# Sampling phase: output stores moved from the sync queue to the scalar queue, the scalar work reordered, and difference buffers released on an earlier count

A Trainium2 kernel in raw Bass, reviewed for correctness before it was run.

## The reference

~~~python
import numpy as np
import jax
import jax.numpy as jnp
def _softmax(x, axis=-1):
    return jax.nn.softmax(x, axis=axis)
def _gelu(x):
    return jax.nn.gelu(x, approximate=True)
def _silu(x):
    return jax.nn.silu(x)
def _sigmoid(x):
    return jax.nn.sigmoid(x)
def _layernorm(x, axis=-1, eps=1e-5):
    m = jnp.mean(x, axis=axis, keepdims=True)
    v = jnp.var(x, axis=axis, keepdims=True)
    return (x - m) / jnp.sqrt(v + eps)
def _scatter_add(tgt, idx, src, axis=0):
    return tgt.at[idx].add(src)
def _segment_sum(src, seg, n):
    return jax.ops.segment_sum(src, seg, n)
kernel_name = 'mk_conv_preact_d4_conv_nchw32_e1967a'
def setup_inputs(seed: int = 0):
    np.random.seed(seed)
    _w = jnp.asarray
    def _rec_inputs():
        import jax
        import jax.numpy as jnp
        _gk = jax.random.key(seed)
        x = -7.109e-05 + 0.9999 * jax.random.normal(jax.random.fold_in(_gk, 1), (16, 32, 256, 256), jnp.float32)
        return x
    x = _rec_inputs()
    def _L0_conv_setup():
        import jax, jax.numpy as jnp
        import numpy as np
        N_ROWS, N_COLS = (4, 4)
        EPS = 1e-05
        key = jax.random.key(seed)
        ks = jax.random.split(key, 4)
        x = jax.random.normal(ks[0], (32, 32, 256, 256), dtype=jnp.float32)
        gamma = jnp.ones((32,), dtype=jnp.float32)
        beta = jnp.zeros((32,), dtype=jnp.float32)
        prelu_a = jnp.full((1,), 0.25, dtype=jnp.float32)
        conv_w = jax.random.normal(ks[1], (32, 32, 3, 3), dtype=jnp.float32) * (1.0 / np.sqrt(32 * 9))
        conv_b = jax.random.normal(ks[2], (32,), dtype=jnp.float32) * 0.01
        return {'x': x, 'gamma': gamma, 'beta': beta, 'prelu_a': prelu_a, 'conv_w': conv_w, 'conv_b': conv_b}
    _L0_conv_all = _L0_conv_setup()
    _L0_conv_in = {k: v for k, v in _L0_conv_all.items() if k in ('gamma', 'beta', 'prelu_a', 'conv_w', 'conv_b', )}
    del _L0_conv_all
    def _L1_conv_setup():
        import jax, jax.numpy as jnp
        import numpy as np
        STRIDE = 1
        PADDING = 1
        key = jax.random.key(seed)
        k1, k2, k3 = jax.random.split(key, 3)
        x = jax.random.normal(k1, (8, 32, 512, 512), dtype=jnp.float32)
        W = jax.random.normal(k2, (32, 32, 3, 3), dtype=jnp.float32)
        b = jax.random.normal(k3, (32,), dtype=jnp.float32)
        return {'x': x, 'W': W, 'b': b}
    _L1_conv_all = _L1_conv_setup()
    _L1_conv_in = {k: v for k, v in _L1_conv_all.items() if k in ('W', 'b', )}
    del _L1_conv_all
    def _L2_conv_setup():
        import jax, jax.numpy as jnp
        import numpy as np
        PI = np.pi
        EPS_A = 0.0001
        def _frft_1d(x, a):
            a = jnp.clip(a, EPS_A, 2.0 - EPS_A)
            N = x.shape[-1]
            x = jnp.fft.ifftshift(x, axes=-1)
            alpha = a * PI / 2.0
            tan_a2 = jnp.tan(a * PI / 4.0)
            sin_a = jnp.sin(alpha)
            n = jnp.arange(N, dtype=jnp.float32) - N // 2
            c1 = jnp.exp(-1j * PI * n ** 2 * tan_a2 / N)
            c2 = jnp.exp(-1j * PI * n ** 2 / (N * sin_a))
            y = jnp.fft.ifft(jnp.fft.fft(x * c1, axis=-1) * c2, axis=-1)
            y = y * c1 / jnp.sqrt(jnp.abs(sin_a) + 1e-12)
            return jnp.fft.fftshift(y, axes=-1)
        def _frft2d(x, ax, ay):
            y = _frft_1d(x, ay)
            y = jnp.swapaxes(_frft_1d(jnp.swapaxes(y, -1, -2), ax), -1, -2)
            return y
        key = jax.random.key(seed)
        kx, = jax.random.split(key, 1)
        B, C, H, W = (4, 32, 256, 256)
        x = jax.random.normal(kx, (B, C, H, W), dtype=jnp.float32)
        alpha = jnp.float32(0.5)
        w = jnp.zeros((C, 2 * C), dtype=jnp.float32)
        w = w.at[jnp.arange(C), jnp.arange(C)].set(1.0)
        return {'x': x, 'alpha': alpha, 'w': w}
    _L2_conv_all = _L2_conv_setup()
    _L2_conv_in = {k: v for k, v in _L2_conv_all.items() if k in ('alpha', 'w', )}
    del _L2_conv_all
    def _L3_conv_setup():
        import jax, jax.numpy as jnp
        import numpy as np
        B, C, H, W, K = (16, 32, 256, 256, 3)
        OFFSET_RANGE_FACTOR = 1.0
        BN_EPS = 1e-05
        def _grid_sample_bilinear(img, grid):
            Bq, Cq, Hq, Wq = img.shape
            gx = (grid[..., 0] + 1.0) * 0.5 * (Wq - 1)
            gy = (grid[..., 1] + 1.0) * 0.5 * (Hq - 1)
            x0 = jnp.floor(gx)
            y0 = jnp.floor(gy)
            wx1 = gx - x0
            wy1 = gy - y0
            def corner(yi, xi, w):
                yc = jnp.clip(yi, 0, Hq - 1).astype(jnp.int32)
                xc = jnp.clip(xi, 0, Wq - 1).astype(jnp.int32)
                valid = (yi >= 0) & (yi <= Hq - 1) & (xi >= 0) & (xi <= Wq - 1)
                v = jax.vmap(lambda im, y, x: im[:, y, x])(img, yc, xc)
                return v * (w * valid.astype(img.dtype))[:, None, :, :]
            return corner(y0, x0, (1 - wy1) * (1 - wx1)) + corner(y0, x0 + 1, (1 - wy1) * wx1) + corner(y0 + 1, x0, wy1 * (1 - wx1)) + corner(y0 + 1, x0 + 1, wy1 * wx1)
        key = jax.random.key(seed)
        ks = jax.random.split(key, 5)
        s = lambda k, shp: jax.random.normal(k, shp, jnp.float32) * 0.1
        return dict(x=jax.random.normal(ks[0], (B, C, H, W), jnp.float32), proj_w=s(ks[1], (C, C, 1, 1)), proj_b=jnp.zeros((C,), jnp.float32), dw_w=s(ks[2], (C, 1, K, K)), dw_b=jnp.zeros((C,), jnp.float32), bn_g=jnp.ones((C,), jnp.float32), bn_b=jnp.zeros((C,), jnp.float32), off_w=s(ks[3], (2, C, 1, 1)))
    _L3_conv_all = _L3_conv_setup()
    _L3_conv_in = {k: v for k, v in _L3_conv_all.items() if k in ('proj_w', 'proj_b', 'dw_w', 'dw_b', 'bn_g', 'bn_b', 'off_w', )}
    del _L3_conv_all
    return {
        "x": x,
        "L0_conv_gamma": _L0_conv_in["gamma"],
        "L0_conv_beta": _L0_conv_in["beta"],
        "L0_conv_prelu_a": _L0_conv_in["prelu_a"],
        "L0_conv_conv_w": _L0_conv_in["conv_w"],
        "L0_conv_conv_b": _L0_conv_in["conv_b"],
        "L1_conv_W": _L1_conv_in["W"],
        "L1_conv_b": _L1_conv_in["b"],
        "L2_conv_alpha": _L2_conv_in["alpha"],
        "L2_conv_w": _L2_conv_in["w"],
        "L3_conv_proj_w": _L3_conv_in["proj_w"],
        "L3_conv_proj_b": _L3_conv_in["proj_b"],
        "L3_conv_dw_w": _L3_conv_in["dw_w"],
        "L3_conv_dw_b": _L3_conv_in["dw_b"],
        "L3_conv_bn_g": _L3_conv_in["bn_g"],
        "L3_conv_bn_b": _L3_conv_in["bn_b"],
        "L3_conv_off_w": _L3_conv_in["off_w"],
    }
def reference(x, L0_conv_gamma, L0_conv_beta, L0_conv_prelu_a, L0_conv_conv_w, L0_conv_conv_b, L1_conv_W, L1_conv_b, L2_conv_alpha, L2_conv_w, L3_conv_proj_w, L3_conv_proj_b, L3_conv_dw_w, L3_conv_dw_b, L3_conv_bn_g, L3_conv_bn_b, L3_conv_off_w):
    import jax
    import jax.numpy as jnp
    def _L0_conv_ref(x, gamma, beta, prelu_a, conv_w, conv_b):
        import jax, jax.numpy as jnp
        import numpy as np
        N_ROWS, N_COLS = (4, 4)
        EPS = 1e-05
        B, C, H, W = x.shape
        rh, rw = (H // N_ROWS, W // N_COLS)
        xr = x.reshape(B, C, N_ROWS, rh, N_COLS, rw)
        xr = xr.transpose(2, 4, 0, 1, 3, 5).reshape(N_ROWS * N_COLS, B, C, rh, rw)
        mean = xr.mean(axis=(1, 3, 4), keepdims=True)
        var = jnp.mean((xr - mean) ** 2, axis=(1, 3, 4), keepdims=True)
        g = gamma[None, None, :, None, None]
        b = beta[None, None, :, None, None]
        y = (xr - mean) * jax.lax.rsqrt(var + EPS) * g + b
        y = jnp.where(y > 0, y, prelu_a[0] * y)
        yb = y.reshape(N_ROWS * N_COLS * B, C, rh, rw)
        out = jax.lax.conv_general_dilated(yb, conv_w, window_strides=(1, 1), padding=((1, 1), (1, 1)), dimension_numbers=('NCHW', 'OIHW', 'NCHW'))
        out = out + conv_b[None, :, None, None]
        out = out.reshape(N_ROWS, N_COLS, B, C, rh, rw)
        out = out.transpose(2, 3, 0, 4, 1, 5).reshape(B, C, H, W)
        return out
    def _L1_conv_ref(x, W, b):
        import jax, jax.numpy as jnp
        import numpy as np
        STRIDE = 1
        PADDING = 1
        out = jax.lax.conv_general_dilated(x, W, window_strides=(STRIDE, STRIDE), padding=((PADDING, PADDING), (PADDING, PADDING)), dimension_numbers=('NCHW', 'OIHW', 'NCHW'))
        out = out + b[None, :, None, None]
        return out
    def _L2_conv_ref(x, alpha, w):
        import jax, jax.numpy as jnp
        import numpy as np
        PI = np.pi
        EPS_A = 0.0001
        def _frft_1d(x, a):
            a = jnp.clip(a, EPS_A, 2.0 - EPS_A)
            N = x.shape[-1]
            x = jnp.fft.ifftshift(x, axes=-1)
            alpha = a * PI / 2.0
            tan_a2 = jnp.tan(a * PI / 4.0)
            sin_a = jnp.sin(alpha)
            n = jnp.arange(N, dtype=jnp.float32) - N // 2
            c1 = jnp.exp(-1j * PI * n ** 2 * tan_a2 / N)
            c2 = jnp.exp(-1j * PI * n ** 2 / (N * sin_a))
            y = jnp.fft.ifft(jnp.fft.fft(x * c1, axis=-1) * c2, axis=-1)
            y = y * c1 / jnp.sqrt(jnp.abs(sin_a) + 1e-12)
            return jnp.fft.fftshift(y, axes=-1)
        def _frft2d(x, ax, ay):
            y = _frft_1d(x, ay)
            y = jnp.swapaxes(_frft_1d(jnp.swapaxes(y, -1, -2), ax), -1, -2)
            return y
        Xc = x.astype(jnp.complex64)
        Y = _frft2d(Xc, alpha, alpha)
        out = jnp.concatenate([jnp.abs(Y), jnp.angle(Y) / PI], axis=1)
        out = jnp.einsum('oc,bchw->bohw', w, out)
        return out.astype(x.dtype)
    def _L3_conv_ref(x, proj_w, proj_b, dw_w, dw_b, bn_g, bn_b, off_w):
        import jax, jax.numpy as jnp
        import numpy as np
        B, C, H, W, K = (16, 32, 256, 256, 3)
        OFFSET_RANGE_FACTOR = 1.0
        BN_EPS = 1e-05
        def _grid_sample_bilinear(img, grid):
            Bq, Cq, Hq, Wq = img.shape
            gx = (grid[..., 0] + 1.0) * 0.5 * (Wq - 1)
            gy = (grid[..., 1] + 1.0) * 0.5 * (Hq - 1)
            x0 = jnp.floor(gx)
            y0 = jnp.floor(gy)
            wx1 = gx - x0
            wy1 = gy - y0
            def corner(yi, xi, w):
                yc = jnp.clip(yi, 0, Hq - 1).astype(jnp.int32)
                xc = jnp.clip(xi, 0, Wq - 1).astype(jnp.int32)
                valid = (yi >= 0) & (yi <= Hq - 1) & (xi >= 0) & (xi <= Wq - 1)
                v = jax.vmap(lambda im, y, x: im[:, y, x])(img, yc, xc)
                return v * (w * valid.astype(img.dtype))[:, None, :, :]
            return corner(y0, x0, (1 - wy1) * (1 - wx1)) + corner(y0, x0 + 1, (1 - wy1) * wx1) + corner(y0 + 1, x0, wy1 * (1 - wx1)) + corner(y0 + 1, x0 + 1, wy1 * wx1)
        out = jnp.einsum('oi,bihw->bohw', proj_w[:, :, 0, 0], x) + proj_b[None, :, None, None]
        h = jax.lax.conv_general_dilated(out, dw_w, window_strides=(1, 1), padding=((1, 1), (1, 1)), feature_group_count=C, dimension_numbers=('NCHW', 'OIHW', 'NCHW'))
        h = h + dw_b[None, :, None, None]
        mean = h.mean(axis=(0, 2, 3))
        var = h.var(axis=(0, 2, 3))
        h = (h - mean[None, :, None, None]) * jax.lax.rsqrt(var + BN_EPS)[None, :, None, None]
        h = h * bn_g[None, :, None, None] + bn_b[None, :, None, None]
        h = jax.nn.gelu(h, approximate=False)
        offset = jnp.einsum('oc,bchw->bohw', off_w[:, :, 0, 0], h)
        Hk, Wk = (offset.shape[2], offset.shape[3])
        rng = jnp.array([1.0 / (Hk - 1.0), 1.0 / (Wk - 1.0)], jnp.float32)
        offset = jnp.tanh(offset) * rng[None, :, None, None] * OFFSET_RANGE_FACTOR
        offset = jnp.transpose(offset, (0, 2, 3, 1))
        ry = jnp.linspace(0.5, Hk - 0.5, Hk, dtype=jnp.float32) / (Hk - 1.0) * 2.0 - 1.0
        rx = jnp.linspace(0.5, Wk - 0.5, Wk, dtype=jnp.float32) / (Wk - 1.0) * 2.0 - 1.0
        ref = jnp.stack(jnp.meshgrid(ry, rx, indexing='ij'), axis=-1)
        pos = offset + ref[None]
        grid = pos[..., ::-1]
        return _grid_sample_bilinear(x, grid)
    def _gn(v, G=16, eps=1e-5):
        B_, C_, H_, W_ = v.shape
        g = v.reshape(B_, G, C_ // G, H_, W_)
        m = jnp.mean(g, axis=(2, 3, 4), keepdims=True)
        s = jnp.var(g, axis=(2, 3, 4), keepdims=True)
        return ((g - m) / jnp.sqrt(s + eps)).reshape(v.shape)
    def _ln_c(v, eps=1e-6):
        m = jnp.mean(v, axis=1, keepdims=True)
        s = jnp.var(v, axis=1, keepdims=True)
        return (v - m) / jnp.sqrt(s + eps)
    def _ln_t(v, eps=1e-5):
        m = jnp.mean(v, axis=-1, keepdims=True)
        s = jnp.var(v, axis=-1, keepdims=True)
        return (v - m) / jnp.sqrt(s + eps)
    def _to_tokens(v):
        B_, C_, H_, W_ = v.shape
        return v.reshape(B_, C_, H_ * W_).transpose(0, 2, 1)
    def _from_tokens(t, like):
        B_, C_, H_, W_ = like.shape
        return t.transpose(0, 2, 1).reshape(B_, C_, H_, W_)
    x = x + _L0_conv_ref(_gn(x), L0_conv_gamma, L0_conv_beta, L0_conv_prelu_a, L0_conv_conv_w, L0_conv_conv_b)
    x = x + _L1_conv_ref(_gn(x), L1_conv_W, L1_conv_b)
    x = x + _L2_conv_ref(_gn(x), L2_conv_alpha, L2_conv_w)
    x = x + _L3_conv_ref(_gn(x), L3_conv_proj_w, L3_conv_proj_b, L3_conv_dw_w, L3_conv_dw_b, L3_conv_bn_g, L3_conv_bn_b, L3_conv_off_w)
    return x
_drawn_inputs = setup_inputs
def setup_inputs(seed=0):
    import zlib
    import numpy as np
    out = dict(_drawn_inputs(seed))
    spreads = {'L0_conv_gamma': (1.0, 0.2),
     'L0_conv_beta': (0.0, 0.1),
     'L3_conv_proj_b': (0.0, 2.0),
     'L3_conv_dw_b': (0.0, 2.0),
     'L3_conv_bn_g': (1.0, 0.6),
     'L3_conv_bn_b': (0.0, 2.0)}
    factors = {'L0_conv_conv_b': 7.31,
     'L3_conv_proj_w': 4.348,
     'L3_conv_dw_w': 4.458,
     'L3_conv_off_w': 3.568}
    for name, (base, spread) in spreads.items():
        noise = np.random.default_rng([zlib.crc32(name.encode()), seed]).standard_normal(out[name].shape)
        drawn = base * np.exp(spread * noise) if base else spread * noise
        out[name] = jnp.asarray(drawn.astype(out[name].dtype))
    for name, factor in factors.items():
        out[name] = (out[name] * factor).astype(out[name].dtype)
    return out
~~~

## The kernel before

This version passed the check below.

Parts that the change does not touch are left out, as marked.

~~~python
from contextlib import ExitStack
import numpy as np
import concourse.bass as bass
from concourse import mybir
FP32 = mybir.dt.float32
BF16 = mybir.dt.bfloat16
FP16 = mybir.dt.float16
U32 = mybir.dt.uint32
U16 = mybir.dt.uint16
ALU = mybir.AluOpType
ACT = mybir.ActivationFunctionType
AX = mybir.AxisListType
C = 32
H = W = 256
R = 4
G = H // R
P = R * C
GS = 8
STRIPS = G // GS
PAIRS = STRIPS // 2
NT = 4
TC = 4
TW = W // TC
CI = 4
EPS = 1e-5
UP = 64.0
BIG = 12582912.0
# ... lines 28 to 35 left out
def build(nc, B, t):
    with ExitStack() as ctx:
        def sb(name, shape, dt=FP32):
            return ctx.enter_context(nc.sbuf_tensor(name, shape, dt))
# ... lines 40 to 47 left out
        for name, shape in (("x1", [B, P, G + 2, W]), ("x2", [R, B * C, G, W]), ("mag", [R, B * C, G, W]),
                            ("ang", [R, B * C, G, W]), ("x3", [B, P, G + 2, W]), ("h", [B, P, G, W])):
            dram[name] = nc.dram_tensor(name + "_dram", shape, FP32, kind="Internal").ap()
        keep = dict(cols=cols, gavg=gavg, cavg=cavg, scale=scale, bias=bias, mean=mean, stats=stats)
        keep["group_sems"] = [ctx.enter_context(nc.semaphore("group_" + name)) for name in
                              ("chain", "to_pe", "from_pe", "to_act", "from_act", "mean_ready", "rows_out")]
        keep["padded_turns"] = 0
        with ExitStack() as tiles:
            tile_scale = tiles.enter_context(nc.sbuf_tensor("tile_scale", [P, B, PAIRS * TC], FP32))
            tile_bias = tiles.enter_context(nc.sbuf_tensor("tile_bias", [P, B, PAIRS * TC], FP32))
# ... lines 58 to 67 left out
def x_stats(nc, B, t, keep, tile_scale, tile_bias):
    NTILE = PAIRS * TC
    with ExitStack() as ctx:
        sb = lambda name, shape: ctx.enter_context(nc.sbuf_tensor("xs_" + name, shape, FP32))
# ... lines 72 to 79 left out
        ps = ctx.enter_context(nc.psum_tensor("xs_ps", [P, 4, 512], FP32))
        sem = lambda name: ctx.enter_context(nc.semaphore("xs_" + name))
# ... lines 82 to 165 left out
        def _(pe):
            for n, (lhs, rhs, cnt) in enumerate(((keep["gavg"], small[:, 0, :], B), (keep["gavg"], small[:, 2, :], B),
                                                 (keep["cavg"], tl[:, 0, :], NTILE), (keep["cavg"], tl[:, 2, :], NTILE))):
                pe.wait_ge(to_pe, n + 1)
                nc.tensor.matmul(ps[:, n, 0:cnt], lhs[:, :], rhs, start=True, stop=True).then_inc(from_pe, 1)
        @block.scalar
        def _(act):
# ... lines 173 to 176 left out
def group_scalars(nc, B, keep, turn, padded):
    CHAIN = 6
    with ExitStack() as ctx:
        sb = lambda name, shape: ctx.enter_context(nc.sbuf_tensor(f"n{turn}_{name}", shape, FP32))
        a, b2, m0 = sb("a", [P, B]), sb("b2", [P, B]), sb("m0", [P, B])
        rows = sb("rows", [P, B, W])
        ps = ctx.enter_context(nc.psum_tensor(f"n{turn}_ps", [P, 2, 512], FP32))
# ... lines 184 to 209 left out
        def _(pe):
            pe.wait_ge(to_pe, 2 * turn + 1)
            nc.tensor.matmul(ps[:, 0, 0:B], keep["gavg"][:, :], m0[:, :], start=True, stop=True).then_inc(from_pe, 1)
            pe.wait_ge(to_pe, 2 * turn + 2)
            nc.tensor.matmul(ps[:, 1, 0:B], keep["gavg"][:, :], b2[:, :], start=True, stop=True).then_inc(from_pe, 1)
        @block.scalar
        def _(act):
# ... lines 217 to 225 left out
def conv_phase(nc, B, t, keep, tag, src, dst, weights, bias_col, tile_scale=None, tile_bias=None):
    tiled = tag == "l0"
    fused = tag == "l3"
    PW = TC * (TW + 2) if tiled else W + 2
    HALF = P // 2
    LB = 4
    BODIES = B * STRIPS // LB
    with ExitStack() as ctx:
        def sb(name, shape, dt=FP32):
            return ctx.enter_context(nc.sbuf_tensor(f"{tag}_{name}", shape, dt))
        def sem(name):
            return ctx.enter_context(nc.semaphore(f"{tag}_{name}"))
# ... lines 238 to 255 left out
        ps = ctx.enter_context(nc.psum_tensor(f"{tag}_ps", [P, 2, NT, 512], FP32))
# ... lines 257 to 268 left out
        LOAD_INC = 16 * 6
        STORE_INC = 16 * (R if tag == "l1" else 1)
        @block.sync
        def _(sp):
# ... lines 273 to 278 left out
            def load(b, g0, k):
                def rows(half, first, last, quarter, off):
                    n = last - first + 1
                    sp.dma_start(raw[k][first * C:(last + 1) * C, half, :, :],
# ... lines 283 to 289 left out
                rows(1, 2, 3, 2, 1)
            def store(b, g0, k):
                if tag == "l1":
                    for r in range(R):
                        o = dst[r, bass.ds(b * C, C), bass.ds(g0, GS), :].rearrange("c g w -> c (g w)")
                        sp.dma_start(o, res[k][r * C:(r + 1) * C, :]).then_inc(stored[k], 16)
                else:
                    o = (dst[bass.ds(b, 1), :, bass.ds(g0 + (0 if fused else 1), GS), :]
                         .rearrange("a p g w -> (a p) (g w)"))
                    sp.dma_start(o, res[k][:, :]).then_inc(stored[k], 16)
            for k in range(LB):
                load(0, k * GS, k)
            per = STRIPS // LB
            with sp.Fori(0, BODIES - 1) as m:
                b, g0 = sp.snap(m // per), sp.snap(m % per * (LB * GS))
                next_b, next_g0 = sp.snap((m + 1) // per), sp.snap((m + 1) % per * (LB * GS))
                for k in range(LB):
                    sp.wait_ge(res_ready[k % 2], (2 * m + (k // 2 + 1)) * NT + 1)
                    store(b, g0 + k * GS, k % 2)
                    load(next_b, next_g0 + k * GS, k)
            for k in range(LB):
                sp.wait_ge(res_ready[k % 2], (2 * (BODIES - 1) + k // 2 + 1) * NT + 1)
                store(B - 1, (STRIPS - LB + k) * GS, k % 2)
            for k in range(2):
                sp.wait_ge(stored[k], 2 * BODIES * STORE_INC + 1)
        def bodies(eng, strip):
            with eng.Fori(0, BODIES) as m:
# ... lines 317 to 319 left out
        def _(act):
            def strip(n, u, k, m):
# ... lines 322 to 335 left out
                else:
# ... lines 337 to 339 left out
                    nc.scalar.activation(pad[h][:, :, :, 1:W + 1].rearrange("p a g w -> p (a g) w"),
                                         raw[k][:, :, :, :].rearrange("p a g w -> p (a g) w"), ACT.Identity,
                                         bias=keep["bias"][:, bass.ds(b, 1)],
                                         scale=keep["scale"][:, bass.ds(b, 1)]).then_inc(pad_ready[h], 1)
            act.wait_ge(w_ready, 1)
            bodies(act, strip)
# ... lines 346 to 351 left out
        def _(pe):
            def strip(n, u, k, m):
                h = k % 2
                pe.wait_ge(pad_ready[h], u + 2)
                pe.wait_ge(res_ready[h], u * NT + 1)
                for j in range(NT):
                    if fused:
# ... lines 359 to 371 left out
        def _(dve):
# ... lines 373 to 409 left out
            def finish(n, u, k):
                h = k % 2
                dve.wait_ge(stored[h], u * STORE_INC + 1)
                for j in range(NT):
                    dve.wait_ge(tile_done[h], u * NT + (j + 2))
                    o = res[h][:, j * 512:(j + 1) * 512]
                    if fused:
                        ins = nc.vector.tensor_scalar(o, ps[:, h, j, :], keep["cols"][:, bias_col:bias_col + 1],
                                                      None, ALU.add)
                    else:
                        for half in range(2):
                            part = slice(half * HALF, (half + 1) * HALF)
                            ins = nc.vector.scalar_tensor_tensor(
                                o[part, :], ps[part, h, j, :], keep["cols"][part, bias_col:bias_col + 1],
                                raw[k][part, half, 2 * j:2 * j + 2, :].rearrange("p g w -> p (g w)"),
                                ALU.add, ALU.add)
                    ins.then_inc(res_ready[h], 1)
                dve.wait_ge(res_ready[h], (u + 1) * NT + 1)
                for j in range(NT):
                    ins = nc.vector.bn_stats(strip_stats[h][:, j, :], res[h][:, j * 512:(j + 1) * 512])
                ins.then_inc(stat_w[h], 1)
                dve.wait_ge(stat_w[h], u + 1)
                nc.vector.tensor_scalar(
                    all_stats[:, bass.ds(n, 1), :].rearrange("p n v -> p (n v)"),
                    strip_stats[h][:, :, :].rearrange("p n v -> p (n v)"), 1.0, None, ALU.mult).then_inc(stat_c, 1)
            def body(m, last):
                for k in range(LB):
                    if tiled and not (last and k == LB - 1):
                        combine(m * 2 + (k + 1) // 2, (k + 1) % 2)
                    finish(m * LB + k, m * 2 + k // 2, k)
            if tiled:
                combine(0, 0)
            with dve.Fori(0, BODIES - 1) as m:
                body(m, False)
            body(BODIES - 1, True)
            dve.wait_ge(stat_c, B * STRIPS)
            for b in range(B):
                nc.vector.bn_aggr(keep["stats"][:, b, :], all_stats[:, b * STRIPS:(b + 1) * STRIPS, :]
                                  .rearrange("p n v -> p (n v)"))
def mix_phase(nc, B, t, keep, x2, mag, ang, x3):
    with ExitStack() as ctx:
        sb = lambda name, shape: ctx.enter_context(nc.sbuf_tensor("mx_" + name, shape, FP32))
        sem = lambda name: ctx.enter_context(nc.semaphore("mx_" + name))
# ... lines 453 to 455 left out
        an = [sb(f"an{k}", [P, GS * W]) for k in range(2)]
        res = [sb(f"res{k}", [P, GS * W]) for k in range(2)]
        strip_stats = [sb(f"sst{k}", [P, NT, 6]) for k in range(2)]
        all_stats = sb("all_stats", [P, B * STRIPS, NT * 6])
        ps = ctx.enter_context(nc.psum_tensor("mx_ps", [P, 2, NT, 512], FP32))
        w_in, w_ready, stat_c, setup = sem("w_in"), sem("w_ready"), sem("stat_c"), sem("setup")
        loaded = [sem(f"loaded{k}") for k in range(2)]
        tile_done = [sem(f"tile_done{k}") for k in range(2)]
        res_ready = [sem(f"res_ready{k}") for k in range(2)]
        stored = [sem(f"stored{k}") for k in range(2)]
        stat_w = [sem(f"stat_w{k}") for k in range(2)]
        block = ctx.enter_context(nc.Block())
        @block.sync
        def _(sp):
            sp.dma_start(wmag[:, :], t["wmag"]).then_inc(w_in, 16)
            sp.dma_start(wang[:, :], t["wang"]).then_inc(w_in, 16)
            def load(b, g0, k):
                for buf, src in ((mg, mag), (an, ang), (raw, x2)):
                    for r in range(R):
                        o = src[r, bass.ds(b * C, C), bass.ds(g0, GS), :].rearrange("c g w -> c (g w)")
                        sp.dma_start(buf[k][r * C:(r + 1) * C, :], o).then_inc(loaded[k], 16)
            def store(b, g0, k):
                o = x3[bass.ds(b, 1), :, bass.ds(g0 + 1, GS), :].rearrange("a p g w -> (a p) (g w)")
                sp.dma_start(o, res[k][:, :]).then_inc(stored[k], 16)
            for k in range(2):
                load(0, k * GS, k)
            with sp.Fori(1, B * PAIRS) as m:
                b, g0 = sp.snap(m // PAIRS), sp.snap(m % PAIRS * (2 * GS))
                old_b, old_g0 = sp.snap((m - 1) // PAIRS), sp.snap((m - 1) % PAIRS * (2 * GS))
                for k in range(2):
                    sp.wait_ge(res_ready[k], m * NT + 1)
                    store(old_b, old_g0 + k * GS, k)
                    load(b, g0 + k * GS, k)
            for k in range(2):
                sp.wait_ge(res_ready[k], B * PAIRS * NT + 1)
                store(B - 1, (STRIPS - 2 + k) * GS, k)
                sp.wait_ge(stored[k], B * PAIRS * 16 + 1)
        @block.tensor
        def _(pe):
            pe.wait_ge(w_ready, 1)
            with pe.Fori(0, B * PAIRS) as m:
                for k in range(2):
                    pe.wait_ge(loaded[k], (m + 1) * (16 * 3 * R))
                    pe.wait_ge(res_ready[k], m * NT + 1)
                    for j in range(NT):
                        cs = slice(j * 512, (j + 1) * 512)
                        nc.tensor.matmul(ps[:, k, j, :], wmag[:, :], mg[k][:, cs], start=True, stop=False)
                        nc.tensor.matmul(ps[:, k, j, :], wang[:, :], an[k][:, cs], start=False, stop=True) \
                            .then_inc(tile_done[k], 1)
        @block.vector
        def _(dve):
# ... lines 507 to 509 left out
            for k in range(2):
                for x in (tile_done[k], res_ready[k], stored[k]):
                    dve.sem_inc(x, 1)
            dve.sem_inc(w_ready, 1)
            with dve.Fori(0, B * PAIRS) as m:
                for k in range(2):
                    dve.wait_ge(stored[k], m * 16 + 1)
                    for j in range(NT):
                        cs = slice(j * 512, (j + 1) * 512)
                        dve.wait_ge(tile_done[k], m * NT + (j + 2))
                        nc.vector.tensor_tensor(res[k][:, cs], ps[:, k, j, :], raw[k][:, cs], ALU.add) \
                            .then_inc(res_ready[k], 1)
                    dve.wait_ge(res_ready[k], (m + 1) * NT + 1)
                    for j in range(NT):
                        ins = nc.vector.bn_stats(strip_stats[k][:, j, :], res[k][:, j * 512:(j + 1) * 512])
                    ins.then_inc(stat_w[k], 1)
                    dve.wait_ge(stat_w[k], m + 1)
                    nc.vector.tensor_scalar(
                        all_stats[:, bass.ds(m * 2 + k, 1), :].rearrange("p n v -> p (n v)"),
                        strip_stats[k][:, :, :].rearrange("p n v -> p (n v)"), 1.0, None, ALU.mult).then_inc(stat_c, 1)
            dve.wait_ge(stat_c, B * STRIPS)
            for b in range(B):
                nc.vector.bn_aggr(keep["stats"][:, b, :], all_stats[:, b * STRIPS:(b + 1) * STRIPS, :]
                                  .rearrange("p n v -> p (n v)"))
def sample_phase(nc, B, t, keep, x3, h, out):
    with ExitStack() as ctx:
        sb = lambda name, shape: ctx.enter_context(nc.sbuf_tensor("sp_" + name, shape, FP32))
        sem = lambda name: ctx.enter_context(nc.semaphore("sp_" + name))
# ... lines 538 to 544 left out
        dx = [sb(f"dx{k}", [P, GS, W]) for k in range(2)]
        dxy = [sb(f"dxy{k}", [P, GS, W]) for k in range(2)]
        u = [sb(f"u{k}", [P, GS, W]) for k in range(2)]
        v = sb("v", [P, GS, W])
        res = [sb(f"res{k}", [P, GS, W]) for k in range(2)]
        half_scale, one_scale = sb("half_scale", [P, B]), sb("one_scale", [P, B])
        bn = sb("bn", [P, 8])
        bs = sb("bs", [P, B])
        ps = ctx.enter_context(nc.psum_tensor("sp_ps", [P, 2, 2, NT // 2, 512], FP32))
        act_passed = sem("act_passed")
        w_in, chain, to_pe, from_pe, to_act, from_act, bn_ready = (
            sem("w_in"), sem("chain"), sem("to_pe"), sem("from_pe"), sem("to_act"), sem("from_act"), sem("bn_ready"))
        h_loaded = [sem(f"h_loaded{k}") for k in range(2)]
        x_loaded = [sem(f"x_loaded{k}") for k in range(2)]
        gelu_done = [sem(f"gelu_done{k}") for k in range(2)]
        off_done, th_ready = sem("off_done"), sem("th_ready")
        edge_ready = [sem(f"edge_ready{k}") for k in range(2)]
        res_ready = [sem(f"res_ready{k}") for k in range(2)]
        stored = [sem(f"stored{k}") for k in range(2)]
        diff = [sem(f"diff{k}") for k in range(2)]
        base_ready, dve_step = sem("base_ready"), sem("dve_step")
        block = ctx.enter_context(nc.Block())
        @block.sync
        def _(sp):
            sp.dma_start(woff[:, :, :], t["woff"]).then_inc(w_in, 16)
            def load_h(b, s, k):
                g0 = s * (2 * GS) + k * GS
                sp.dma_start(hb[k][:, :], h[bass.ds(b, 1), :, bass.ds(g0, GS), :]
                             .rearrange("a p g w -> (a p) (g w)")).then_inc(h_loaded[k], 16)
            def load_x(b, s, k):
                g0 = s * (2 * GS) + k * GS
                at = lambda parts, off: (x3[bass.ds(b, 1), parts, bass.ds(g0 + off, GS), :]
                                         .rearrange("a p g w -> (a p) g w"))
                sp.dma_start(x0[k][:, :, 0:W], at(slice(0, P), 1)).then_inc(x_loaded[k], 16)
                sp.dma_start(x1[k][0:P - C, :, 0:W], at(slice(C, P), 1)).then_inc(x_loaded[k], 16)
                sp.dma_start(x1[k][P - C:P, :, 0:W], at(slice(0, C), 2)).then_inc(x_loaded[k], 16)
            def store(n, k):
                sp.dma_start(out[bass.ds(n, 1), :, :].rearrange("n p v -> (n p) v"),
                             res[k][:, :, :].rearrange("p g w -> p (g w)")).then_inc(stored[k], 16)
            for k in range(2):
                load_h(0, 0, k)
                load_x(0, 0, k)
            with sp.Fori(1, B * PAIRS) as m:
                b, s, n = sp.snap(m // PAIRS), sp.snap(m % PAIRS), sp.snap(m * 2)
                for k in range(2):
                    sp.wait_ge(off_done, n * 2 + (2 * k - 2))
                    load_h(b, s, k)
                    sp.wait_ge(diff[k], m * 3)
                    sp.wait_ge(base_ready, n + (k - 1))
                    load_x(b, s, k)
                    sp.wait_ge(res_ready[k], m + 1)
                    store(n + (k - 2), k)
            for k in range(2):
                sp.wait_ge(res_ready[k], B * PAIRS + 1)
                store(B * STRIPS - 2 + k, k)
                sp.wait_ge(stored[k], B * PAIRS * 16 + 1)
        @block.gpsimd
        def _(pool):
            with pool.Fori(0, B * PAIRS) as m:
                for k in range(2):
                    pool.wait_ge(x_loaded[k], (m + 1) * 48)
                    pool.wait_ge(edge_ready[k], m + 1)
                    pool.wait_ge(res_ready[k], m + 1)
                    nc.gpsimd.tensor_tensor(dy[k][:, :, :], x1[k][:, :, :], x0[k][:, :, :], ALU.subtract) \
                        .then_inc(diff[k], 1)
                    nc.gpsimd.tensor_tensor(dx[k][:, :, :], x0[k][:, :, 1:W + 1], x0[k][:, :, 0:W], ALU.subtract) \
                        .then_inc(diff[k], 1)
                    pool.wait_ge(diff[k], m * 3 + 1)
                    nc.gpsimd.tensor_tensor(dxy[k][:, :, :], dy[k][:, :, 1:W + 1], dy[k][:, :, 0:W], ALU.subtract) \
                        .then_inc(diff[k], 1)
        @block.scalar
        def _(act):
            act.wait_ge(to_act, 1)
            nc.scalar.activation(bn[:, 4:5], bn[:, 4:5], ACT.Sqrt).then_inc(from_act, 1)
            act.wait_ge(bn_ready, 1)
            def prepare(m, k):
                b = act.snap(m // PAIRS) if not isinstance(m, int) else m // PAIRS
                act.wait_ge(h_loaded[k], (m + 1) * 16)
                nc.scalar.activation(hb[k][:, :], hb[k][:, :], ACT.Gelu, bias=bn[:, 6:7], scale=bn[:, 5:6]) \
                    .then_inc(gelu_done[k], 1)
                act.wait_ge(x_loaded[k], (m + 1) * 48)
                act.wait_ge(res_ready[k], m + 1)
                act.sem_inc(act_passed, 1)
                for tile in (x0, x1):
                    ins = nc.scalar.activation(tile[k][:, :, W:W + 1], tile[k][:, :, 0:1], ACT.Identity,
                                               bias=keep["mean"][:, bass.ds(b, 1)], scale=0.0)
                ins.then_inc(edge_ready[k], 1)
                nc.scalar.activation(base[k][:, :, :], x0[k][:, :, 0:W], ACT.Identity,
                                     bias=keep["bias"][:, bass.ds(b, 1)],
                                     scale=one_scale[:, bass.ds(b, 1)]).then_inc(base_ready, 1)
            def offsets(m, k):
                for half in range(2):
                    act.wait_ge(off_done, m * 4 + (2 * k + half + 1))
                    nc.scalar.activation(
                        th[k][:, :, half * (GS // 2):(half + 1) * (GS // 2), :].rearrange("p a g w -> p a (g w)"),
                        ps[:, half, :, :, :].rearrange("p a j n -> p a (j n)"), ACT.Tanh).then_inc(th_ready, 1)
            prepare(0, 0)
            with act.Fori(0, B * PAIRS - 1) as m:
                prepare(m, 1)
                offsets(m, 0)
                prepare(m + 1, 0)
                offsets(m, 1)
            prepare(B * PAIRS - 1, 1)
            offsets(B * PAIRS - 1, 0)
            offsets(B * PAIRS - 1, 1)
        @block.tensor
        def _(pe):
            pe.wait_ge(to_pe, 1)
            nc.tensor.matmul(ps[:, 0, 0, 0, 0:1], keep["cavg"][:, :], bn[:, 0:1], start=True, stop=True).then_inc(from_pe, 1)
            pe.wait_ge(to_pe, 2)
            nc.tensor.matmul(ps[:, 0, 1, 0, 0:1], keep["cavg"][:, :], bn[:, 2:3], start=True, stop=True).then_inc(from_pe, 1)
            pe.wait_ge(bn_ready, 1)
            pe.wait_ge(w_in, 16)
            with pe.Fori(0, B * PAIRS) as m:
                for k in range(2):
                    pe.wait_ge(gelu_done[k], m + 1)
                    for half in range(2):
                        pe.wait_ge(th_ready, m * 4 + (2 * k + half + 1))
                        for a in range(2):
                            for j in range(NT // 2):
                                at = (half * (NT // 2) + j) * 512
                                ins = nc.tensor.matmul(ps[:, half, a, j, :], woff[:, a, :], hb[k][:, at:at + 512],
                                                       start=True, stop=True)
                        ins.then_inc(off_done, 1)
        @block.vector
        def _(dve):
            link = Chain(dve, chain)
            mu, var = keep["stats"][:, :, 0], keep["stats"][:, :, 1]
            link(nc.vector.reduce_sum(bn[:, 1:2], mu, axis=AX.X))
            nc.vector.tensor_scalar(bn[:, 0:1], bn[:, 1:2], 1.0 / B, None, ALU.mult).then_inc(to_pe, 1)
            dve.wait_ge(from_pe, 1)
            link(nc.vector.tensor_copy(bn[:, 3:4], ps[:, 0, 0, 0, 0:1]))
            link(nc.vector.tensor_scalar(bs[:, :], mu, bn[:, 3:4], None, ALU.subtract))
            link(nc.vector.tensor_tensor(bs[:, :], bs[:, :], bs[:, :], ALU.mult))
            link(nc.vector.tensor_tensor(bs[:, :], bs[:, :], var, ALU.add))
            link(nc.vector.reduce_sum(bn[:, 1:2], bs[:, :], axis=AX.X))
            nc.vector.tensor_scalar(bn[:, 2:3], bn[:, 1:2], 1.0 / B, None, ALU.mult).then_inc(to_pe, 1)
            dve.wait_ge(from_pe, 2)
            nc.vector.tensor_scalar(bn[:, 4:5], ps[:, 0, 1, 0, 0:1], EPS, None, ALU.add).then_inc(to_act, 1)
            dve.wait_ge(from_act, 1)
            link(nc.vector.reciprocal(bn[:, 7:8], bn[:, 4:5]))
            link(nc.vector.tensor_scalar(bn[:, 5:6], bn[:, 7:8], keep["cols"][:, COL_BNG:COL_BNG + 1], None, ALU.mult))
            link(nc.vector.tensor_tensor(bn[:, 7:8], bn[:, 3:4], bn[:, 5:6], ALU.mult))
            link(nc.vector.tensor_tensor(bn[:, 6:7], keep["cols"][:, COL_BNB:COL_BNB + 1], bn[:, 7:8], ALU.subtract))
            link(nc.vector.tensor_scalar(half_scale[:, :], keep["scale"][:, :], 0.5, None, ALU.mult))
            link(nc.vector.tensor_scalar(one_scale[:, :], keep["scale"][:, :], 1.0, None, ALU.add))
            for k in range(2):
                for x in (stored[k], res_ready[k]):
                    dve.sem_inc(x, 1)
            dve.sem_inc(th_ready, 2)
            dve.sem_inc(bn_ready, 1)
            with dve.Fori(0, B * PAIRS) as m:
                b, s = dve.snap(m // PAIRS), dve.snap(m % PAIRS)
                for k in range(2):
                    n = m * 2 + k
                    ty, tx = th[k][:, 0, :, :], th[k][:, 1, :, :]
                    dve.wait_ge(diff[k], (m + 1) * 3)
                    dve.wait_ge(th_ready, n * 2 + 4)
                    nc.vector.scalar_tensor_tensor(u[k][:, :, :], ty, 1.0, dxy[k][:, :, :], ALU.add, ALU.mult) \
                        .then_inc(dve_step, 1)
                    nc.vector.scalar_tensor_tensor(v[:, :, :], ty, 1.0, dy[k][:, :, 0:W], ALU.add, ALU.mult) \
                        .then_inc(dve_step, 1)
                    dve.wait_ge(dve_step, n * 5 + 1)
                    nc.vector.scalar_tensor_tensor(u[k][:, :, :], u[k][:, :, :], 0.5, dx[k][:, :, :], ALU.mult, ALU.add) \
                        .then_inc(dve_step, 1)
                    dve.wait_ge(dve_step, n * 5 + 3)
                    nc.vector.scalar_tensor_tensor(u[k][:, :, :], tx, 1.0, u[k][:, :, :], ALU.add, ALU.mult) \
                        .then_inc(dve_step, 1)
                    dve.wait_ge(dve_step, n * 5 + 4)
                    nc.vector.tensor_tensor(u[k][:, :, :], u[k][:, :, :], v[:, :, :], ALU.add).then_inc(dve_step, 1)
                    dve.wait_ge(dve_step, n * 5 + 5)
                    dve.wait_ge(base_ready, n + 1)
                    dve.wait_ge(stored[k], m * 16 + 1)
                    nc.vector.scalar_tensor_tensor(
                        res[k][:, :, :], u[k][:, :, :], half_scale[:, bass.ds(b, 1)], base[k][:, :, :],
                        ALU.mult, ALU.add).then_inc(res_ready[k], 1)
def fourier_phase(nc, B, t, keep, x2, mag, ang):
    NG = B * C // CI
    K2 = 2 * W
    NPH = 2 * W + 6
    with ExitStack() as ctx:
        def sb(name, shape, dt=FP32):
            return ctx.enter_context(nc.sbuf_tensor("ft_" + name, shape, dt))
        def sem(name):
            return ctx.enter_context(nc.semaphore("ft_" + name))
        row_m = sb("row_m", [P, 2, 2, 2, W], FP16)
        col_m = sb("col_m", [P, 2, 2, 3, W], FP16)
        img_scale, img_bias = sb("img_scale", [P, B * C]), sb("img_bias", [P, B * C])
        fourier_tables(nc, B, t, keep, row_m, col_m, img_scale, img_bias, NPH)
        raw = [sb(f"raw{k}", [P, 2, CI, W]) for k in range(2)]
        xf = sb("xf", [P, 2, CI, W])
        xh = [sb(f"xh{k}", [P, 2, CI, W], FP16) for k in range(2)]
        xl = [sb(f"xl{k}", [P, 2, CI, W], FP16) for k in range(2)]
        zh = [sb(f"zh{k}", [P, 2, K2], FP16) for k in range(2)]
        zl = [sb(f"zl{k}", [P, 2, K2], FP16) for k in range(2)]
        y = [sb(f"y{k}", [P, CI, 2, K2]) for k in range(2)]
        sq = sb("sq", [P, CI, 2, K2])
        d = sb("d", [P, CI * 2, W])
        e = sb("e", [P, CI * 2, W])
        f = sb("f", [P, CI * 2, W])
        turn = sb("turn", [P, CI * 2, W])
        flip = sb("flip", [P, CI * 2, W])
        mg = [sb(f"mg{k}", [P, CI, 2, W]) for k in range(2)]
        an = [sb(f"an{k}", [P, CI, 2, W]) for k in range(2)]
        ps_a = ctx.enter_context(nc.psum_tensor("ft_psa", [P, 2, 2, 512], FP32))
        ps_b = ctx.enter_context(nc.psum_tensor("ft_psb", [P, 2, 2, 512], FP32))
        loaded = [sem(f"loaded{k}") for k in range(2)]
        stored = [sem(f"stored{k}") for k in range(2)]
        xf_ready, xh_ready, xn_ready, a_done, zh_done, z_done, b_done, y_done = (
            sem("xf_ready"), sem("xh_ready"), sem("xn_ready"), sem("a_done"), sem("zh_done"), sem("z_done"),
# ... lines 755 to 760 left out
        def groups(eng, part):
            part(0, 0, 0, 0, False)
            part(1, 1, 0, 1, False)
            with eng.Fori(1, NG // 2 - 1) as v:
                part(v * 2, 0, v, 2, False)
                part(v * 2 + 1, 1, v, 2, False)
            part(NG - 2, 0, NG // 2 - 1, 2, False)
            part(NG - 1, 1, NG // 2 - 1, 2, True)
        @block.sync
        def _(sp):
            def load(c0, k):
                for r in range(R):
                    sp.dma_start(raw[k][64 * (r % 2):64 * (r % 2) + 64, r // 2, :, :],
                                 x2[r, bass.ds(c0, CI), :, :].rearrange("c g w -> g c w")).then_inc(loaded[k], 16)
            def store(c0, k):
                for buf, dst in ((mg, mag), (an, ang)):
                    for r in range(R):
                        sp.dma_start(dst[r, bass.ds(c0, CI), :, :].rearrange("c g w -> g c w"),
                                     buf[k][64 * (r % 2):64 * (r % 2) + 64, :, r // 2, :]).then_inc(stored[k], 16)
            load(0, 0)
            load(CI, 1)
            sp.wait_ge(xf_ready, 1)
            load(2 * CI, 0)
            with sp.Fori(0, NG // 2 - 2) as v:
                c0 = sp.snap(v * (2 * CI))
                sp.wait_ge(xf_ready, v * 2 + 2)
                load(c0 + 3 * CI, 1)
                sp.wait_ge(post_done, v * 2 + 3)
                store(c0, 0)
                sp.wait_ge(xf_ready, v * 2 + 3)
                load(c0 + 4 * CI, 0)
                sp.wait_ge(post_done, v * 2 + 4)
                store(c0 + CI, 1)
            sp.wait_ge(xf_ready, NG - 2)
            load((NG - 1) * CI, 1)
            for q in range(NG - 4, NG):
                sp.wait_ge(post_done, q + 3)
                store(q * CI, q % 2)
            for k in range(2):
                sp.wait_ge(stored[k], NG // 2 * (16 * 2 * R) + 1)
        @block.tensor
        def _(pe):
            def rows(k, i):
# ... lines 804 to 810 left out
                ins.then_inc(a_done, 1)
            def part(q, k, u, before, last):
                for i in range(CI):
                    n = q * CI + i
                    if not (last and i == CI - 1):
                        if i == CI - 1:
                            pe.wait_ge(xn_ready, q + 2)
                        pe.wait_ge(z_done, n + 1)
                        rows(k if i < CI - 1 else 1 - k, (i + 1) % CI)
                    pe.wait_ge(z_done, n + 2)
                    pe.wait_ge(y_done, n + 1)
# ... lines 822 to 841 left out
        @block.gpsimd
        def _(pool):
            with pool.Fori(0, NG // 2) as v:
                for k in range(2):
                    pool.wait_ge(xf_ready, v * 2 + (k + 1))
                    pool.sem_inc(pool_passed, 1)
                    nc.gpsimd.tensor_copy(xh[k][:, :, :, :], xf[:, :, :, :]).then_inc(xh_ready, 1)
                    pool.wait_ge(xh_ready, v * 2 + (k + 1))
                    nc.gpsimd.tensor_tensor(xl[k][:, :, :, :], xf[:, :, :, :], xh[k][:, :, :, :], ALU.subtract) \
                        .then_inc(xn_ready, 1)
        @block.scalar
        def _(act):
            act.sem_inc(y_done, 2)
            def take_z(n, i):
                act.wait_ge(a_done, n + 1)
# ... lines 857 to 873 left out
            def root(q, k, u):
                act.wait_ge(stored[k], u * (16 * 2 * R) + 1)
                act.wait_ge(sum_done, q + 2)
                nc.scalar.activation(flat(mg[k][:, :, :, :]), d[:, :, :], ACT.Sqrt).then_inc(mag_done, 1)
# ... lines 878 to 883 left out
            def arctan(q):
                act.wait_ge(ratio_done, q + 1)
                nc.scalar.activation(e[:, :, :], d[:, :, :], ACT.Arctan).then_inc(atan_done, 1)
            def part(q, k, u, before, last):
                p, pk, pu = q - 1, 1 - k, u - (1 - k)
                for i in range(CI):
# ... lines 890 to 913 left out
        def _(dve):
# ... lines 915 to 931 left out
            STEPS = 4
# ... lines 933 to 958 left out
            def angle(q, k, u):
                dve.wait_ge(stored[k], u * (16 * 2 * R) + 1)
                dve.wait_ge(atan_done, q + 1)
                nc.vector.scalar_tensor_tensor(flat(an[k][:, :, :, :]), e[:, :, :], -1.0 / np.pi, turn[:, :, :],
                                               ALU.mult, ALU.add).then_inc(post_done, 1)
            def part(q, k, u, before, last):
                p, pk, pu = q - 1, 1 - k, u - (1 - k)
                for i in range(CI):
# ... lines 967 to 991 left out
def fourier_tables(nc, B, t, keep, row_m, col_m, img_scale, img_bias, NPH):
    K2 = 2 * W
    with ExitStack() as ctx:
        sb = lambda name, shape: ctx.enter_context(nc.sbuf_tensor("fm_" + name, shape, FP32))
        sem = lambda name: ctx.enter_context(nc.semaphore("fm_" + name))
# ... lines 997 to 1009 left out
        ps = ctx.enter_context(nc.psum_tensor("fm_ps", [P, 8, 512], FP32))
# ... lines 1011 to 1118 left out
_COLS = ("L0_conv_gamma", "L0_conv_beta", "L0_conv_prelu_a", "L0_conv_conv_b", "L1_conv_b", "L3_conv_dw_b",
         "L3_conv_bn_g", "L3_conv_bn_b", "L2_conv_alpha")
HALF_ROWS = ((0, 1, -1, 2), (1, 4, 2, 3))
# ... lines 1122 to 1162 left out
def layout(inputs):
    x = np.asarray(inputs["x"])
    B = x.shape[0]
# ... lines 1166 to 1170 left out
    for n, name in enumerate(_COLS):
        v = np.asarray(inputs[name]).reshape(-1)
        cols[:, n] = np.tile(v, R) if v.size == C else v[0]
# ... lines 1174 to 1188 left out
    a["ind_p"] = np.broadcast_to(np.tile(pb, R), (P, P))
# ... lines 1190 to 1194 left out
def program(nc, arrays, B):
    t = {k: nc.dram_tensor("in_" + k, v.shape, mybir.dt.from_np(v.dtype), kind="ExternalInput").ap()
         for k, v in arrays.items()}
    t["out"] = nc.dram_tensor("out_0", [B * STRIPS, P, GS * W], FP32, kind="ExternalOutput").ap()
# ... lines 1199 to 1210 left out
~~~

## The change

The change lets the sampling phase prefetch further ahead. The sync engine now only issues loads. The scalar engine stores each finished strip in a new `turn_over` step, which also builds `base`, so the edge columns of the next strip no longer wait for the previous result. GpSimd refills `dy`, `dx` and `dxy` once the vector engine has finished its third step on the strip two back, counted on `dve_step`, which now starts at 10.

~~~diff
--- before.py
+++ after.py
@@ -577,35 +577,29 @@
                                          .rearrange("a p g w -> (a p) g w"))
                 sp.dma_start(x0[k][:, :, 0:W], at(slice(0, P), 1)).then_inc(x_loaded[k], 16)
                 sp.dma_start(x1[k][0:P - C, :, 0:W], at(slice(C, P), 1)).then_inc(x_loaded[k], 16)
                 sp.dma_start(x1[k][P - C:P, :, 0:W], at(slice(0, C), 2)).then_inc(x_loaded[k], 16)
-            def store(n, k):
-                sp.dma_start(out[bass.ds(n, 1), :, :].rearrange("n p v -> (n p) v"),
-                             res[k][:, :, :].rearrange("p g w -> p (g w)")).then_inc(stored[k], 16)
             for k in range(2):
                 load_h(0, 0, k)
                 load_x(0, 0, k)
             with sp.Fori(1, B * PAIRS) as m:
-                b, s, n = sp.snap(m // PAIRS), sp.snap(m % PAIRS), sp.snap(m * 2)
+                b, s = sp.snap(m // PAIRS), sp.snap(m % PAIRS)
+                counts = [(sp.snap(m * 4 + (2 * k - 2)), sp.snap(m * 3), sp.snap(m * 2 + (k - 1))) for k in range(2)]
                 for k in range(2):
-                    sp.wait_ge(off_done, n * 2 + (2 * k - 2))
+                    offsets, differences, bases = counts[k]
+                    sp.wait_ge(off_done, offsets)
                     load_h(b, s, k)
-                    sp.wait_ge(diff[k], m * 3)
-                    sp.wait_ge(base_ready, n + (k - 1))
+                    sp.wait_ge(diff[k], differences)
+                    sp.wait_ge(base_ready, bases)
                     load_x(b, s, k)
-                    sp.wait_ge(res_ready[k], m + 1)
-                    store(n + (k - 2), k)
-            for k in range(2):
-                sp.wait_ge(res_ready[k], B * PAIRS + 1)
-                store(B * STRIPS - 2 + k, k)
-                sp.wait_ge(stored[k], B * PAIRS * 16 + 1)
         @block.gpsimd
         def _(pool):
             with pool.Fori(0, B * PAIRS) as m:
                 for k in range(2):
+                    n = m * 2 + k
                     pool.wait_ge(x_loaded[k], (m + 1) * 48)
                     pool.wait_ge(edge_ready[k], m + 1)
-                    pool.wait_ge(res_ready[k], m + 1)
+                    pool.wait_ge(dve_step, n * 5 + 3)
                     nc.gpsimd.tensor_tensor(dy[k][:, :, :], x1[k][:, :, :], x0[k][:, :, :], ALU.subtract) \
                         .then_inc(diff[k], 1)
                     nc.gpsimd.tensor_tensor(dx[k][:, :, :], x0[k][:, :, 1:W + 1], x0[k][:, :, 0:W], ALU.subtract) \
                         .then_inc(diff[k], 1)
@@ -616,20 +610,29 @@
         def _(act):
             act.wait_ge(to_act, 1)
             nc.scalar.activation(bn[:, 4:5], bn[:, 4:5], ACT.Sqrt).then_inc(from_act, 1)
             act.wait_ge(bn_ready, 1)
+            sample = lambda m: m // PAIRS if isinstance(m, int) else act.snap(m // PAIRS)
             def prepare(m, k):
-                b = act.snap(m // PAIRS) if not isinstance(m, int) else m // PAIRS
+                b = sample(m)
                 act.wait_ge(h_loaded[k], (m + 1) * 16)
                 nc.scalar.activation(hb[k][:, :], hb[k][:, :], ACT.Gelu, bias=bn[:, 6:7], scale=bn[:, 5:6]) \
                     .then_inc(gelu_done[k], 1)
                 act.wait_ge(x_loaded[k], (m + 1) * 48)
-                act.wait_ge(res_ready[k], m + 1)
                 act.sem_inc(act_passed, 1)
                 for tile in (x0, x1):
                     ins = nc.scalar.activation(tile[k][:, :, W:W + 1], tile[k][:, :, 0:1], ACT.Identity,
                                                bias=keep["mean"][:, bass.ds(b, 1)], scale=0.0)
                 ins.then_inc(edge_ready[k], 1)
+            def store(n, k):
+                nc.scalar.dma_start(out[bass.ds(n, 1), :, :].rearrange("n p v -> (n p) v"),
+                                    res[k][:, :, :].rearrange("p g w -> p (g w)")).then_inc(stored[k], 16)
+            def turn_over(m, k, first=False):
+                b = sample(m)
+                act.wait_ge(res_ready[k], m + 1)
+                act.sem_inc(act_passed, 1)
+                if not first:
+                    store(m * 2 + (k - 2), k)
                 nc.scalar.activation(base[k][:, :, :], x0[k][:, :, 0:W], ACT.Identity,
                                      bias=keep["bias"][:, bass.ds(b, 1)],
                                      scale=one_scale[:, bass.ds(b, 1)]).then_inc(base_ready, 1)
             def offsets(m, k):
@@ -637,17 +640,27 @@
                     act.wait_ge(off_done, m * 4 + (2 * k + half + 1))
                     nc.scalar.activation(
                         th[k][:, :, half * (GS // 2):(half + 1) * (GS // 2), :].rearrange("p a g w -> p a (g w)"),
                         ps[:, half, :, :, :].rearrange("p a j n -> p a (j n)"), ACT.Tanh).then_inc(th_ready, 1)
+            last = B * PAIRS - 1
             prepare(0, 0)
-            with act.Fori(0, B * PAIRS - 1) as m:
+            turn_over(0, 0, True)
+            prepare(0, 1)
+            offsets(0, 0)
+            turn_over(0, 1, True)
+            with act.Fori(1, B * PAIRS) as m:
+                prepare(m, 0)
+                offsets(m - 1, 1)
+                turn_over(m, 0)
                 prepare(m, 1)
                 offsets(m, 0)
-                prepare(m + 1, 0)
-                offsets(m, 1)
-            prepare(B * PAIRS - 1, 1)
-            offsets(B * PAIRS - 1, 0)
-            offsets(B * PAIRS - 1, 1)
+                turn_over(m, 1)
+            offsets(last, 1)
+            for k in range(2):
+                act.wait_ge(res_ready[k], B * PAIRS + 1)
+                store(B * STRIPS - 2 + k, k)
+            for k in range(2):
+                act.wait_ge(stored[k], B * PAIRS * 16 + 1)
         @block.tensor
         def _(pe):
             pe.wait_ge(to_pe, 1)
             nc.tensor.matmul(ps[:, 0, 0, 0, 0:1], keep["cavg"][:, :], bn[:, 0:1], start=True, stop=True).then_inc(from_pe, 1)
@@ -691,8 +704,9 @@
             for k in range(2):
                 for x in (stored[k], res_ready[k]):
                     dve.sem_inc(x, 1)
             dve.sem_inc(th_ready, 2)
+            dve.sem_inc(dve_step, 10)
             dve.sem_inc(bn_ready, 1)
             with dve.Fori(0, B * PAIRS) as m:
                 b, s = dve.snap(m // PAIRS), dve.snap(m % PAIRS)
                 for k in range(2):
@@ -703,17 +717,17 @@
                     nc.vector.scalar_tensor_tensor(u[k][:, :, :], ty, 1.0, dxy[k][:, :, :], ALU.add, ALU.mult) \
                         .then_inc(dve_step, 1)
                     nc.vector.scalar_tensor_tensor(v[:, :, :], ty, 1.0, dy[k][:, :, 0:W], ALU.add, ALU.mult) \
                         .then_inc(dve_step, 1)
-                    dve.wait_ge(dve_step, n * 5 + 1)
+                    dve.wait_ge(dve_step, n * 5 + 11)
                     nc.vector.scalar_tensor_tensor(u[k][:, :, :], u[k][:, :, :], 0.5, dx[k][:, :, :], ALU.mult, ALU.add) \
                         .then_inc(dve_step, 1)
-                    dve.wait_ge(dve_step, n * 5 + 3)
+                    dve.wait_ge(dve_step, n * 5 + 13)
                     nc.vector.scalar_tensor_tensor(u[k][:, :, :], tx, 1.0, u[k][:, :, :], ALU.add, ALU.mult) \
                         .then_inc(dve_step, 1)
-                    dve.wait_ge(dve_step, n * 5 + 4)
+                    dve.wait_ge(dve_step, n * 5 + 14)
                     nc.vector.tensor_tensor(u[k][:, :, :], u[k][:, :, :], v[:, :, :], ALU.add).then_inc(dve_step, 1)
-                    dve.wait_ge(dve_step, n * 5 + 5)
+                    dve.wait_ge(dve_step, n * 5 + 15)
                     dve.wait_ge(base_ready, n + 1)
                     dve.wait_ge(stored[k], m * 16 + 1)
                     nc.vector.scalar_tensor_tensor(
                         res[k][:, :, :], u[k][:, :, :], half_scale[:, bass.ds(b, 1)], base[k][:, :, :],
~~~

## The check

The check is the build for the chip, then a run in the instruction-level simulator with its race detector on. The run must end, and the outputs must be finite and agree with the reference within bounds. The ways it can end:

A. it passes
B. a data race: two accesses to the same memory (SBUF, PSUM or DRAM) that nothing orders, a PSUM bank conflict among them
C. a semaphore race: a wait that different increments can meet, or an increment or clear that is not ordered with a wait and can change what the wait sees
D. deadlock or hang: instructions wait on each other for ever, whether the build finds the cycle, the simulator stops, or the run times out
E. NaN or inf turns up in an output or on the way
F. wrong values: finite, but they differ from the reference by more than the check allows
G. a read of memory that was never written or still holds another tile's data, or an access out of bounds
H. the build refuses the kernel: no space, an operand or instruction that the hardware rules do not allow, or a check of the builder such as low-precision accumulation
I. the chip stops the program with an error

## The review, before the run

Strips are numbered n = 2m + k. B is 16 and PAIRS is 4, so m runs from 0 to 63.

**Difference buffers (least trusted place).** GpSimd used to wait for `res_ready[k]`. It now has `pool.wait_ge(dve_step, n * 5 + 3)`.
- The vector engine reads `dxy[k]` in step 1, `dy[k]` in step 2 and `dx[k]` in step 3.
- With the initial `dve.sem_inc(dve_step, 10)`, step 3 of strip n-2 brings the count to 10 + 5(n-2) + 3 = 5n + 3, which is exact.
- Strips 0 and 1 need 3 and 8, which the initial 10 covers.
- The vector engine's own waits all moved by 10, to 11, 13, 14 and 15.
- The seed comes before `bn_ready`, so no step can precede it. Only the vector engine increments this semaphore.

**`th[k]`.** Tanh of strip (m,k) overwrites what the vector engine reads in steps 1, 2 and 4 of (m-1,k). `turn_over(m, 0)` precedes `offsets(m, 0)`, and `turn_over(m, 1)` precedes `offsets(m, 1)` in the next trip or the epilogue. Each waits for `res_ready[k]` at m + 1, so this is safe.

**`u[k]`, `v`.** The path through GpSimd no longer orders the last read of `u[k]` before its rewrite. The `th_ready` wait at 2n + 4 still does, because that Tanh follows the `res_ready[k]` wait. `v` is covered by the `n * 5 + 15` wait of the preceding strip.

**`x0`, `x1`.**
- `load_x` waits for `diff[k]` at 3m and `base_ready` at 2m + k - 1. These are all three subtractions and the base of (m-1,k).
- The edge write in `prepare` lost its `res_ready` wait. It still waits for `x_loaded[k]`, whose DMA was issued only after GpSimd finished reading the old edge columns.
- Another load on `x_loaded[k]` cannot start before both readers have passed their waits.

**`base[k]`.** It is rewritten after `res_ready[k]` reaches m + 1. It is read after `base_ready` reaches n + 1, and the increments still come in strip order.

**`res[k]` and stores.**
- `turn_over(m, k)` stores strip 2m + k - 2 after the matching `res_ready` wait. The epilogue stores 126 and 127, so all 128 strips are written once.
- The vector engine waits for `stored[k]` at 16m + 1 before it overwrites, so two stores never share the semaphore in flight.
- The final wait, 64·16 + 1 = 1025, is met exactly and now sits on the scalar engine.
- The Trainium skill's "DMA: Bandwidth & Descriptors" page allows plain copies from the ACT queue.

**Progress.**
- `prepare(1, 0)` needs `off_done` at 2, `diff[0]` at 3 and `base_ready` at 1. The prologue provides all three.
- `offsets(0, 1)` needs the PE to see `th_ready` at 3 and 4, given by `offsets(0, 0)`.
- `turn_over(1, 0)` needs vector strip 0, whose `th_ready` of 4, base and differences exist.
- `prepare(1, 1)` needs `off_done` at 4 and `base_ready` at 2, from `turn_over(0, 1)`.
- `turn_over(1, 1)` needs strip 1, with `th_ready` at 6 after `offsets(0, 1)`.
- GpSimd's strip 2 needs `dve_step` at 13, which strip 0 supplies. `turn_over(2, 0)` needs `stored[0]` at 17, issued in `turn_over(1, 0)`. The pattern repeats without a cycle.

**PSUM, `hb`.** The PE and Tanh handshakes keep their counts. `load_h` still waits for 4m + 2k - 2, after both halves of the previous strip.

**Build, indices, numerics.** Tile shapes and arithmetic are unchanged. The store index starts at 0 for m = 1, k = 0. The sync loop holds eight snapped values and the scalar body snaps `m // PAIRS` four times, so register pressure is a small build risk.

Chances: A 87%, B 4%, C 3%, D 2%, E 0.5%, F 1%, G 0.5%, H 1.5%, I 0.5%.

Forecast: A

## The result

The version passed the check.

## Which parts matter

Each of these was run through the same check:

- the change without its part at lines 695 to 715 (from `dve.sem_inc(bn_ready, 1)`) of the kernel before: deadlocked ("DeadlockException: Deadlock detected! / simulate(): machine quiescent with 23 timeline(s) still parked — deadlock: /   core 0 I-5702: parked on SemWait { wait: SyncWait { sync_type: semaphore, id: 248, ant_name: Some("sp_dve_step"), wait_mode: sem_ge_reg, wait_value: None, wait_reg: Some("Pool_tmp_5699") }, receive_overhead_ns: 35 }")

## Why

B is 16 in the reference and PAIRS is 4, so m runs from 0 to 63 and strip n is 2m + k.

**Difference buffers.** GpSimd rewrites `dy`, `dx` and `dxy` behind `pool.wait_ge(dve_step, n * 5 + 3)`. The vector engine reads `dxy[k]` in its first step, `dy[k]` in its second and `dx[k]` in its third.

Each strip adds five to `dve_step`, and `dve.sem_inc(dve_step, 10)` adds ten before the loop. After the third step of strip n-2 the count is 10 + 5(n-2) + 3 = 5n + 3, which is the value waited for. All later increments come from the same engine in order, so the count cannot reach 5n + 3 earlier.

**The seed.** Strips 0 and 1 have no strip two back. Their waits are 3 and 8, and the initial ten meets both before any step has run; with no seed nothing in the kernel meets the first of them. One run bears on this: it reverts lines 695 to 715 of the kernel before, which takes out the seed and returns the four vector waits to 1, 3, 4 and 5.

In the GpSimd block the wait on `dve_step` stands before the three subtractions that raise `diff[k]`. In the vector block `dve.wait_ge(diff[k], (m + 1) * 3)` stands before the first operation that raises `dve_step`. Without the seed, GpSimd at strip 0 wants 3 while the count is 0. The vector engine wants `diff[0]` at 3, which GpSimd has not raised. The run ended in a deadlock with a wait on `sp_dve_step` parked, its register named `Pool_tmp_5699`, which fits this cycle.

**The shifted vector waits.** Ten more on the count needs ten more in `n * 5 + 11`, `+ 13`, `+ 14` and `+ 15`. With the seed but the old constants, those waits would be met before the steps they wait for have finished, leaving the reads of `u[k]` and `v` unordered. That form was not run, because the reverted part holds seed and constants together.

**`th[k]` and `u[k]`.** GpSimd no longer waits for `res_ready[k]`, so it no longer carries that ordering to the vector engine. The scalar engine does. `turn_over(m, k)` waits for `res_ready[k]` at m + 1 and comes before `offsets(m, k)`. The vector engine then waits for `th_ready` at 2n + 4, which is the second Tanh of that call. Placing `offsets(m, k)` ahead of its `turn_over` would let Tanh overwrite `tx` before step 4 of the strip two back (not run).

**`x0`, `x1` and `base`.** The early edge write is safe because `x_loaded[k]` belongs to a load issued after `diff[k]` reached 3m, so the old edge columns had been read. The same load waits for `base_ready` at 2m + k - 1, the base of (m-1, k). `base[k]` itself is rewritten only after `res_ready[k]` reaches m + 1. The snapped `counts` in the sync loop keep the old values.

**Stores.** `turn_over(m, k)` issues strip 2m + k - 2 after its result is counted, and the epilogue issues 126 and 127. The vector engine waits for `stored[k]` at 16m + 1 before reusing `res[k]`. The last wait is 64·16 + 1 = 1025, with nothing to spare.

The one partial run proves only that seed and constants, taken together, are needed. The orderings of `th`, `u`, `x0` and `res` rest on the code and on the full version passing the race detector.

## On a chip

A pass does not show whether the reordering gains time: the Trainium skill's page "DMA: Bandwidth & Descriptors" says that DMAs from the sync and scalar queues share the same 16 engines, so moving the stores adds no DMA bandwidth; what it can gain is issue time and loads that no longer queue behind the waits for results. GpSimd can now start its subtractions earlier beside vector operations with two SBUF inputs, and the page "SBUF — State Buffer" says that such pairs block each other; no chip run is shown.

## The review in hindsight

The forecast was right, and the place it trusted least is the one the extra run bears on. The deciding step was the count "10 + 5(n-2) + 3 = 5n + 3, which is exact", together with "Strips 0 and 1 need 3 and 8, which the initial 10 covers." The second sentence covers the two waits that have no strip two back. The run without the seed and the shifted constants stopped on this semaphore.

The review also looked for the ordering lost when GpSimd dropped `res_ready[k]`, and found its replacement through `th_ready` for `u[k]`. That dependency is easy to miss, since the removed line guarded a different buffer.

It did not spell out what the unseeded form would do, which would have shown the cycle with `diff[k]`. Nothing in the conclusion depended on that.

## What to carry to other kernels

When a wait moves from a per-buffer counter to a step counter shared by both buffers, compute the count at the first two strips as well as in steady state: a wait that reaches two strips back must be met there by something, here a seed, and otherwise it can close a cycle with the engine that does the counting. When a counter is seeded, move every other wait on it by the same amount. When a wait is dropped, list every buffer it ordered, including those it ordered only through another engine, and find the line that now does so.
